# Gated cross-attention block with ternary squared-ReLU feed-forward and low-rank term

A Trainium2 kernel in raw Bass, and a series of changes to it. Each change is traced through the code, then its result is given.

The kernel runs layer norm, cross-attention with a residual, a second layer norm and a ternary squared-ReLU feed-forward with a low-rank term over `NS` slices of `TOK` tokens. Each engine has its own hand-ordered stream, and semaphores with running counts order every exchange between them. A head pass, a `Fori` loop and a last pass of `both` overlap the attention of slice `i` with the feed-forward of slice `f = i - 1`, and a tail finishes the last feed-forward. The tensor engine fills the banks of `ps_s`, `ps_t`, `ps_h` and `ps_o`; the scalar engine takes high parts and relus out of them and computes the exponentials, the vector engine takes low parts and residuals, and the Pool engine squares, normalises and adds. The banks and the `RING` slots of `relu` and `square` are reused, so waits protect readers as well as writers.

## The inputs

The reference program's inputs, by name, type and shape:

~~~text
x: float32 [2, 1024, 256]
ctx_768: float32 [2, 77, 192]
mask_BxS2_bk0: bool [2, 77]
g_xattn: float32 [1]
g_ffn: float32 [1]
L0_xattn_W_q: float32 [256, 512]
L0_xattn_W_k: float32 [192, 512]
L0_xattn_W_v: float32 [192, 512]
L0_xattn_W_o: float32 [512, 256]
L0_xattn_b_o: float32 [256]
L0_ffn_fast_b: float32 [16, 16]
L0_ffn_w_fc: float32 [1024, 256]
L0_ffn_w_proj: float32 [256, 1024]
L0_ffn_u: float32 [1024, 16]
L0_ffn_v: float32 [16, 256]
L0_ffn_gate: float32 []
~~~

## The kernel

This version passes the check below. Parts that the changes do not touch are left out, as marked.

~~~python
from contextlib import ExitStack
import concourse.bass as bass
from concourse import mybir
ALU = mybir.AluOpType
ACT = mybir.ActivationFunctionType
AX = mybir.AxisListType
F32 = mybir.dt.float32
F32R = mybir.dt.float32r
BF16 = mybir.dt.bfloat16
U8 = mybir.dt.uint8
P = 128
LN_EPS = 1e-5
SCALE_FLOOR = 1e-5
MASKED = -3.38e38
def block_kernel(nc, x, context, mask, g_xattn, g_ffn, w_q, w_k, w_v, w_o, b_o, fast_b, w_fc, w_proj,
                 u, v, gate, out):
    B, SEQ, D = x.shape
    J, C = context.shape[1:]
    INNER = w_q.shape[1]
    DH = 64
    HEADS = INNER // DH
    HID = w_fc.shape[0]
    RANK = u.shape[1]
    TT = 4
    TOK = TT * P
    NS = B * SEQ // TOK
    SPB = SEQ // TOK
    GROUPS = 4
    GP = P // GROUPS
    KD = D // P
    KI = INNER // P
    KH = HID // P
    HJ = HEADS * J
    HALF = HJ // 2
    BJ = B * J
    KC = (HJ + P - 1) // P
    CH = C // 2
    LASTROWS = HJ - (KC - 1) * P
    ATTN_SCALE = DH ** -0.5
    RING = 4
    ctx = ExitStack()
    with ctx:
        def sb(name, shape, dt=F32):
            return ctx.enter_context(nc.sbuf_tensor(name, shape, dt))
        def sem(name):
            return ctx.enter_context(nc.semaphore(name))
        with ExitStack() as passing:
            def early(name, shape, dt=F32):
                return passing.enter_context(nc.sbuf_tensor(name, shape, dt))
# ... lines 50 to 124 left out
        ps_s = ctx.enter_context(nc.psum_tensor("ps_s", [P, 2, 512], F32))
        ps_t = ctx.enter_context(nc.psum_tensor("ps_t", [P, 2, 512], F32))
        ps_h = ctx.enter_context(nc.psum_tensor("ps_h", [P, 2, 512], F32))
        ps_o = ctx.enter_context(nc.psum_tensor("ps_o", [P, 2, 512], F32))
# ... lines 129 to 163 left out
        PER_S = KC + 2 * KD
        assert KC == TT + 1
        def probs_fill(i, c):
            return KD + PER_S * i + c
        def ln1_fill(i, k):
            return KD + PER_S * i + KC + k
        def ln2_fill(i, k, last):
            return KD + PER_S * i + KC + k + (0 if last else KD)
# ... lines 172 to 176 left out
        A_BANKS = (7, 0, 1, 4, 5, 6, 7, 0)
        VO_BANKS = (2, 3, 4, 5, 4)
        SCORES0 = (ps_s, ps_o, ps_s, ps_o)
        POOL_SQUARES = (0, 1, 2, 4, 5, 6, 7)
        ACT_SQUARES = (3,)
        def squares_before(f, m):
            return len(POOL_SQUARES) * f + POOL_SQUARES.index(m)
        def batch(i):
            return i // SPB
        ATTN_OUT = (ps_s[:, 0], ps_s[:, 1], ps_o[:, 1], ps_s[:, 0])
        FFN_OUT = (ps_o[:, 0], ps_s[:, 1], ps_o[:, 0], ps_o[:, 1])
        FIRST_OUT = (ps_o[:, 0], ps_o[:, 1], ps_o[:, 0], ps_o[:, 1])
        LAST_Z = ps_s[:, 0]
        LAST_H = (ps_h[:, 0], ps_h[:, 1], ps_s[:, 1], ps_s[:, 0], ps_t[:, 0], ps_t[:, 1], ps_h[:, 0], ps_h[:, 1])
        LAST_DVE_RELUS = (1, 4)
        def wait_last_relu(engine, m):
            if m in LAST_DVE_RELUS:
                engine.wait_ge(dve_relu_done, LAST_DVE_RELUS.index(m) + 1)
            else:
                before = sum(n < m for n in LAST_DVE_RELUS)
                engine.wait_ge(relu_done, KH * (NS - 1) + m - before + 1)
        LAST_Y = (ps_o[:, 0], ps_o[:, 1], ps_s[:, 1], ps_s[:, 0])
        block = ctx.enter_context(nc.Block())
        @block.sync
        def _(sp):
# ... lines 202 to 218 left out
            for s in range(1, NS):
                sp.dma_start(x_sb[:, s].rearrange("p t d -> p (t d)"), x_dram[s]).then_inc(x_in[s], 16)
            with sp.Fori(0, NS - 1) as s:
                sp.wait_ge(y_added, TT * s + TT)
# ... lines 223 to 228 left out
        def _(pool):
            pool.memset(ident[:], 0.0).then_inc(consts_ready, 1)
            pool.wait_ge(consts_ready, 1)
            pool.affine_select(out=ident[:], in_=ident[:], compare_op=ALU.not_equal, fill=1.0, base=0,
# ... lines 233 to 247 left out
            def rstd2_step(i, part):
                pool.wait_ge(ln2_var, 2 * i + part + 1)
                tiles = LN2_PARTS[part]
                pool.tensor_tensor(rstd2[:, tiles], var2[:, tiles], minus_half[:, tiles], ALU.pow).then_inc(ln2_rstd, 1)
            def normalise(i, t):
                pool.wait_ge(inv_done, TT * i + t + 1)
                p3 = probs[:, t].rearrange("p (h j) -> p h j", h=HEADS)
                pool.tensor_tensor(p3, p3, inv_sum[:, t].unsqueeze(2).to_broadcast([P, HEADS, J]),
                                   ALU.mult).then_inc(p_ready, 1)
            def square_step(f, m, head=False):
                pool.wait_ge(relu_done, KH * f + m + 1)
                if not (head and m < RING):
                    pool.wait_ge(r2_lo_done, KH * f + m - RING + 1)
                pool.tensor_tensor(square[:, m % RING], relu[:, m % RING], relu[:, m % RING],
                                   ALU.mult).then_inc(square_done, 1)
            def add_step(f, t):
                pool.wait_ge(y_scaled_done, TT * f + t + 1)
                pool.tensor_tensor(x_sb[:, f, t], y_scaled[:, t % 2], x_sb[:, f, t], ALU.add).then_inc(y_added, 1)
            rstd1_step(0)
# ... lines 267 to 272 left out
            def below1_step(t):
                pool.wait_ge(scale1_done, 3)
                pool.tensor_scalar(below1[:, t], wfc_sb[:, t], scale1[:, t, 2:3], None, ALU.is_lt).then_inc(below1_done, 1)
            def below2_step(k):
                pool.wait_ge(scale2_done, 2)
                pool.tensor_scalar(below2[:, k], wproj_sb[:, k], scale2[:, k, 2:3], None, ALU.is_lt).then_inc(below2_done, 1)
            def above2_step(k):
                pool.tensor_scalar(above2[:], wproj_sb[:, k], scale2[:, k, 1:2], None, ALU.is_gt).then_inc(above2_done, 1)
# ... lines 281 to 298 left out
            def both(i, last=False, head=False):
                f = i - 1
                normalise(i, 0)
                square_step(f, 0, head)
                square_step(f, 1, head)
                normalise(i, 1)
                square_step(f, 2, head)
                normalise(i, 2)
                square_step(f, 4)
                square_step(f, 5)
                square_step(f, 6)
                if not last:
                    rstd1_step(i + 1)
                square_step(f, 7)
                add_step(f, 0)
                rstd2_step(i, 0)
                rstd2_step(i, 1)
                for t in range(1, TT):
                    add_step(f, t)
# ... lines 318 to 321 left out
            for m in range(0, KH, 2):
                wait_last_relu(pool, m)
                pool.wait_ge(r2_lo_done, KH * (NS - 1) + m - RING + 1)
                pool.tensor_tensor(square[:, m % RING], relu[:, m % RING], relu[:, m % RING],
                                   ALU.mult).then_inc(square_even_done, 1)
        @block.scalar
        def _(act):
# ... lines 329 to 331 left out
            def split_ln(fill, to):
                for k in range(KD):
                    split_hi(fill(k), ps_t[:, (1 + k) % 2], to[:, k])
            def split_probs(i, c):
                split_hi(probs_fill(i, c), *probs_views(c, pT_hi))
            def exp_heads(t):
# ... lines 338 to 346 left out
            def relu_step(f, m, head=False):
                act.wait_ge(h_filled, KH * f + m + 1)
                if m - RING in POOL_SQUARES:
                    act.wait_ge(square_done, squares_before(f, m - RING) + 1)
                elif m < RING and m + RING in POOL_SQUARES and not head:
                    act.wait_ge(square_done, squares_before(f - 1, m + RING) + 1)
                act.activation(relu[:, m % RING], ps_h[:, m % 2], ACT.Relu, scale=scale1[:, m, 0:1]).then_inc(relu_done, 1)
            def normalise_xn(i):
                act.wait_ge(shift1_done, i)
# ... lines 356 to 362 left out
            def square_full(f, m, head=False):
                act.wait_ge(relu_done, KH * f + m + 1)
                if not (head and m < RING):
                    act.wait_ge(r2_lo_done, KH * f + m - RING + 1)
                act.activation(square[:, m % RING], relu[:, m % RING], ACT.Square).then_inc(act_square_done, 1)
            def square_hi(f, m):
                act.wait_ge(relu_done, KH * f + m + 1)
                act.activation(r2_hi[:, m], relu[:, m % RING], ACT.Square).then_inc(r2_hi_done, 1)
            act.wait_ge(consts_ready, 2)
            act.activation(tanh_g[:, 0:1], minus_half[:, 0:1], ACT.Tanh)
# ... lines 373 to 424 left out
            act.wait_ge(bank0_filled, 1)
            act.activation(fbT[:], banks[0][0:RANK, 0:P], ACT.Identity).then_inc(fbT_ready, 1)
            vo_step(3)
            vo_step(4)
            split_probs(0, 0)
            act.activation(col_scale[:], banks[0][:, P:P + D], ACT.Identity).then_inc(col_ready, 1)
            split_probs(0, 1)
            act.wait_ge(bvT_filled, 1)
# ... lines 433 to 455 left out
            def both(i, last=False, head=False):
                f = i - 1
                if head:
                    split_ln(lambda k: ln2_fill(f, k, False), x2nT_hi)
                    exp_step(i, 0)
                    z_hi(f)
                else:
                    z_hi(f)
                    exp_step(i, 0)
                relu_step(f, 0, head)
                square_hi(f, 0)
                exp_step(i, 1)
                relu_step(f, 1, head)
                split_probs(i, 0)
                square_hi(f, 1)
                if head:
                    w2_step(0)
                    w2_step(1)
                relu_step(f, 2, head)
                exp_step(i, 2)
                square_hi(f, 2)
                relu_step(f, 3, head)
                square_hi(f, 3)
                square_full(f, 3, head)
                split_probs(i, 1)
                relu_step(f, 4)
                exp_step(i, 3)
                square_hi(f, 4)
                relu_step(f, 5)
                split_probs(i, 2)
                relu_step(f, 6)
                square_hi(f, 5)
                split_probs(i, 3)
                split_probs(i, 4)
                square_hi(f, 6)
                relu_step(f, 7)
                square_hi(f, 7)
                if not last:
                    normalise_xn(i + 1)
                    split_ln(lambda k: ln1_fill(i, k), xnT_hi)
                split_ln(lambda k: ln2_fill(i, k, last), x2nT_hi)
# ... lines 497 to 501 left out
            for m in range(KH):
                if m not in LAST_DVE_RELUS:
                    act.wait_ge(h_filled, KH * (NS - 1) + m + 1)
                    act.wait_ge(r2_lo_done, KH * (NS - 1) + m - RING + 1)
                    act.activation(relu[:, m % RING], LAST_H[m], ACT.Relu, scale=scale1[:, m, 0:1]).then_inc(relu_done, 1)
                wait_last_relu(act, m)
                act.activation(r2_hi[:, m], relu[:, m % RING], ACT.Square).then_inc(r2_hi_done, 1)
        @block.vector
        def _(dve):
            def settled():
                dve.wait_ge(ident_ready, 1)
            def ln1_stats_step(i, t):
                settled()
                dve.bn_stats(stats1[:, t], x_sb[:, i, t]).then_inc(ln1_stats, 1)
            def ln1_moments_step(i):
                dve.wait_ge(ln1_stats, TT * i + TT)
                settled()
                for t in range(TT):
                    last = dve.bn_aggr(moments1[:, t], stats1[:, t])
                last.then_inc(ln1_moments, 1)
                dve.wait_ge(ln1_moments, i + 1)
                dve.tensor_scalar(var1[:], moments1[:, :, 1], LN_EPS, None, ALU.add).then_inc(ln1_var, 1)
            def shift1_step(i):
                dve.wait_ge(ln1_rstd, i + 1)
                settled()
                dve.scalar_tensor_tensor(out=shift1[:], in0=moments1[:, :, 0], scalar=-1.0, in1=rstd1[:],
                                         op0=ALU.mult, op1=ALU.mult).then_inc(shift1_done, 1)
            def ln1_normalise():
                dve.wait_ge(ln1_rstd, 1)
                for t in range(TT):
                    last = dve.tensor_scalar(xn[:, t], x_sb[:, 0, t], moments1[:, t, 0:1], rstd1[:, t:t + 1],
                                             ALU.subtract, ALU.mult)
                last.then_inc(xn_ready, 1)
            def residual_add(i, t, at=ATTN_OUT):
                dve.wait_ge(o_filled, TT * i + t + 1)
                dve.tensor_tensor(x_sb[:, i, t], at[t][:, 0:D], x_sb[:, i, t], ALU.add).then_inc(x2_done, 1)
            def ln2_stats_step(i, t):
                dve.wait_ge(x2_done, TT * i + t + 1)
                settled()
                dve.bn_stats(stats2[:, t], x_sb[:, i, t]).then_inc(ln2_stats, 1)
            def ln2_moments_step(i, t):
                dve.wait_ge(ln2_stats, TT * i + t + 1)
                settled()
                dve.bn_aggr(moments2[:, t], stats2[:, t]).then_inc(ln2_moments, 1)
            def residual(i, t, at=ATTN_OUT):
                residual_add(i, t, at)
                ln2_stats_step(i, t)
                ln2_moments_step(i, t)
            def ln2_var_step(i, part):
                tiles = LN2_PARTS[part]
                dve.wait_ge(ln2_moments, TT * i + tiles.stop)
                dve.tensor_scalar(var2[:, tiles], moments2[:, tiles, 1], LN_EPS, None, ALU.add).then_inc(ln2_var, 1)
            def ln2_normalise(i, part):
                dve.wait_ge(ln2_rstd, 2 * i + part + 1)
                for t in range(LN2_PARTS[part].start, LN2_PARTS[part].stop):
                    last = dve.tensor_scalar(x2n[:, t], x_sb[:, i, t], moments2[:, t, 0:1], rstd2[:, t:t + 1],
                                             ALU.subtract, ALU.mult)
                last.then_inc(x2n_ready, 1)
            def split_lo(f, ps, hi, lo):
                dve.wait_ge(t_hi_done, f + 1)
                dve.tensor_tensor(lo, ps, hi.bitcast(F32), ALU.subtract).then_inc(t_lo_done, 1)
            def split_probs(i, c):
                ps, hi = probs_views(c, pT_hi)
                split_lo(probs_fill(i, c), ps, hi, probs_views(c, pT_lo)[1])
            def split_xn(i, k):
                split_lo(ln1_fill(i, k), ps_t[:, (1 + k) % 2], xnT_hi[:, k], xnT_lo[:, k])
            def split_x2n(i, k, last=False):
                split_lo(ln2_fill(i, k, last), ps_t[:, (1 + k) % 2], x2nT_hi[:, k], x2nT_lo[:, k])
            heads4 = ps_s[:, :, 0:HALF].rearrange("p b (h j) -> p b h j", h=HEADS // 2)
            def shift_step(i, t):
                dve.wait_ge(s_filled, TT * i + t + 1)
                dve.tensor_reduce(neg_max[:, t], heads4, AX.X, ALU.max, negate=True).then_inc(max_done, 1)
                dve.wait_ge(max_done, TT * i + t + 1)
                shift = neg_max[:, t].rearrange("p (b h) -> p b h", b=2).unsqueeze(3).to_broadcast([P, 2, HEADS // 2, J])
                dve.tensor_tensor(probs[:, t].rearrange("p (b h j) -> p b h j", b=2, h=HEADS // 2), heads4, shift,
                                  ALU.add).then_inc(shifted, 1)
            def sum_step(i, t):
                dve.wait_ge(exp_done, TT * i + t + 1)
                dve.tensor_reduce(row_sum[:, t], probs[:, t].rearrange("p (h j) -> p h j", h=HEADS), AX.X,
                                  ALU.add).then_inc(sum_done, 1)
                dve.wait_ge(sum_done, TT * (i - 1) + t + 1)
                dve.reciprocal(inv_sum[:, t], row_sum[:, t]).then_inc(inv_done, 1)
            def normalise_last(i):
                dve.wait_ge(inv_done, TT * i + TT)
                p3 = probs[:, TT - 1].rearrange("p (h j) -> p h j", h=HEADS)
                dve.tensor_tensor(p3, p3, inv_sum[:, TT - 1].unsqueeze(2).to_broadcast([P, HEADS, J]),
                                  ALU.mult).then_inc(p_last_ready, 1)
            def z_lo(f, to=ps_h[:, 1]):
                dve.wait_ge(z_hi_done, f + 1)
                rows = slice(2 * GP, 3 * GP)
                dve.tensor_tensor(z[rows], to[rows], z[rows].bitcast(F32), ALU.subtract).then_inc(z_ready, 1)
            def split_square(f, m):
                if m in POOL_SQUARES:
                    dve.wait_ge(square_done, squares_before(f, m) + 1)
                else:
                    dve.wait_ge(act_square_done, len(ACT_SQUARES) * f + ACT_SQUARES.index(m) + 1)
                dve.wait_ge(r2_hi_done, KH * f + m + 1)
                dve.tensor_tensor(r2_lo[:, m], square[:, m % RING], r2_hi[:, m].bitcast(F32),
                                  ALU.subtract).then_inc(r2_lo_done, 1)
            def y_step(f, t, head=False):
                dve.wait_ge(y_filled, TT * f + t + 1)
                if not (head and t < 2):
                    dve.wait_ge(y_added, TT * f + t - 1)
                dve.tensor_tensor(y_scaled[:, t % 2], FFN_OUT[t][:, 0:D], col_scale[:],
                                  ALU.mult).then_inc(y_scaled_done, 1)
            def a_split(n):
                c, m = divmod(n, KD)
                dve.wait_ge(a_hi_done, n + 1)
                view = [a[:, m, :, 2 * c * J:2 * (c + 1) * J].rearrange("p b (h j) -> p h b j", h=2) for a in (a_lo, a_hi)]
                dve.tensor_tensor(view[0], banks[A_BANKS[n]][:, 0:2 * BJ].rearrange("p (h b j) -> p h b j", h=2, b=B),
                                  view[1].bitcast(F32), ALU.subtract).then_inc(a_lo_done, 1)
            dve.wait_ge(x_in[0], 16)
            for t in range(TT):
                ln1_stats_step(0, t)
            ln1_moments_step(0)
            for n in range(3):
                a_split(n)
            ln1_normalise()
            for n in range(3, KD * KI):
                a_split(n)
            dve.tensor_copy(ident_bf[:], ident[:]).then_inc(ident_bf_ready, 1)
            dve.tensor_copy(select[:], ident[0:RANK, 0:GP].unsqueeze(1).to_broadcast([RANK, GROUPS, GP])).then_inc(select_ready, 1)
            for k in range(KD):
                split_lo(k, ps_t[:, (1 + k) % 2], xnT_hi[:, k], xnT_lo[:, k])
            dve.wait_ge(wfc_in, 16)
            dve.tensor_reduce(scale1[:, :, 0], wfc_sb[:], AX.X, ALU.add, apply_absolute_value=True).then_inc(scale1_done, 1)
            dve.wait_ge(scale1_done, 1)
            dve.tensor_scalar(scale1[:, :, 0], scale1[:, :, 0], 1.0 / D, SCALE_FLOOR, ALU.mult, ALU.max).then_inc(scale1_done, 1)
            dve.wait_ge(scale1_done, 2)
            dve.tensor_scalar(scale1[:, :, 1], scale1[:, :, 0], 0.5, None, ALU.mult)
            dve.tensor_scalar(scale1[:, :, 2], scale1[:, :, 0], -0.5, None, ALU.mult).then_inc(scale1_done, 1)
            def ternary1(t):
                dve.wait_ge(below1_done, t + 1)
                dve.scalar_tensor_tensor(out=tern1[:, t], in0=wfc_sb[:, t], scalar=scale1[:, t, 1:2], in1=below1[:, t],
                                         op0=ALU.is_gt, op1=ALU.subtract).then_inc(tern1_done, 1)
            def max_step(t):
                dve.wait_ge(s_filled, t + 1)
                heads = SCORES0[t][:, :, 0:HALF].rearrange("p b (h j) -> p b h j", h=HEADS // 2)
                dve.tensor_reduce(neg_max[:, t], heads, AX.X, ALU.max, negate=True).then_inc(max_done, 1)
            def inv_step(t):
                dve.wait_ge(exp_done, t + 1)
                dve.reciprocal(inv_sum[:, t], row_sum[:, t]).then_inc(inv_done, 1)
            def vo_step(n):
                dve.wait_ge(vo_hi_done, n + 1)
                dve.scalar_tensor_tensor(out=vo_lo[:, 2 * n:2 * n + 2],
                                         in0=banks[VO_BANKS[n]].rearrange("p (k d) -> p k d", k=2),
                                         scalar=tanh_g[:, 0:1], in1=vo_hi[:, 2 * n:2 * n + 2].bitcast(F32),
                                         op0=ALU.mult, op1=ALU.subtract).then_inc(vo_lo_done, 1)
            max_step(0)
            dve.wait_ge(abs2_done, KD)
            dve.tensor_scalar(scale2[:, :, 0], scale2[:, :, 0], 1.0 / HID, SCALE_FLOOR, ALU.mult, ALU.max).then_inc(scale2_done, 1)
            dve.wait_ge(scale2_done, 1)
            dve.tensor_scalar(scale2[:, :, 1], scale2[:, :, 0], 0.5, None, ALU.mult)
            dve.tensor_scalar(scale2[:, :, 2], scale2[:, :, 0], -0.5, None, ALU.mult).then_inc(scale2_done, 1)
            dve.reciprocal(inv_scale1[:], scale1[:, :, 0]).then_inc(scale1_done, 1)
            dve.wait_ge(scale1_done, 4)
            dve.wait_ge(lowrank_in, 48)
# ... lines 659 to 682 left out
            for s in range(1, NS):
                dve.wait_ge(x_in[s], 16)
            for t in range(TT):
                ln1_stats_step(1, t)
# ... lines 687 to 700 left out
            split_probs(0, 4)
            dve.wait_ge(below2_done, KD)
            dve.scalar_tensor_tensor(out=tern2[:, 1], in0=wproj_sb[:, 1], scalar=scale2[:, 1, 1:2], in1=below2[:, 1],
                                     op0=ALU.is_gt, op1=ALU.subtract).then_inc(tern2_half_ready, 1)
            def uT_split(n):
                dve.wait_ge(uT_hi_done, n + 1)
                rows = slice(GP, 2 * GP)
                dve.tensor_tensor(uT[rows, 4 * n:4 * n + 4], banks[4 + n][rows].rearrange("p (t n) -> p t n", t=4),
                                  uT[rows, 4 * n:4 * n + 4].bitcast(F32), ALU.subtract).then_inc(uT_ready, 1)
            residual_add(0, 0, FIRST_OUT)
            uT_split(0)
            ln2_stats_step(0, 0)
            residual_add(0, 1, FIRST_OUT)
            ln2_moments_step(0, 0)
            ln2_stats_step(0, 1)
            residual_add(0, 2, FIRST_OUT)
            ln2_moments_step(0, 1)
            ln2_stats_step(0, 2)
            split_xn(0, 0)
            ln2_moments_step(0, 2)
            split_xn(0, 1)
            ln2_var_step(0, 0)
            residual(0, 3, FIRST_OUT)
            ln2_var_step(0, 1)
            ln2_normalise(0, 0)
            ln2_normalise(0, 1)
            def both(i, last=False, head=False):
                f = i - 1
                if head:
                    shift_step(i, 0)
                    uT_split(1)
                    split_x2n(f, 0)
                    split_x2n(f, 1)
                else:
                    shift_step(i, 0)
                    z_lo(f)
                if not last:
                    ln1_stats_step(i + 1, 0)
                sum_step(i, 0)
                if head:
                    z_lo(f)
                shift_step(i, 1)
                if not last:
                    ln1_stats_step(i + 1, 1)
                    ln1_stats_step(i + 1, 2)
                split_square(f, 0)
                sum_step(i, 1)
                shift_step(i, 2)
                split_probs(i, 0)
                split_square(f, 1)
                sum_step(i, 2)
                if not last:
                    ln1_stats_step(i + 1, 3)
                shift_step(i, 3)
                split_probs(i, 1)
                split_square(f, 2)
                sum_step(i, 3)
                normalise_last(i)
                split_probs(i, 2)
                if not last:
                    ln1_moments_step(i + 1)
                split_square(f, 3)
                split_probs(i, 3)
                split_probs(i, 4)
                split_square(f, 4)
                split_square(f, 5)
                residual_add(i, 0)
                split_square(f, 6)
                ln2_stats_step(i, 0)
                if not last:
                    shift1_step(i + 1)
                ln2_moments_step(i, 0)
                residual_add(i, 1)
                split_square(f, 7)
                ln2_stats_step(i, 1)
                ln2_moments_step(i, 1)
                residual_add(i, 2)
                y_step(f, 0, head=head)
                ln2_stats_step(i, 2)
                ln2_moments_step(i, 2)
                ln2_var_step(i, 0)
                if not last:
                    split_xn(i, 0)
                    split_xn(i, 1)
                residual(i, 3)
# ... lines 786 to 790 left out
                split_x2n(i, 0, last)
                split_x2n(i, 1, last)
                y_step(f, 3)
            both(1, head=True)
            with dve.Fori(2, NS - 1) as i:
                both(i)
            both(NS - 1, last=True)
            f = NS - 1
            z_lo(f, LAST_Z)
            def last_relu(m):
                dve.wait_ge(h_filled, KH * f + m + 1)
                dve.tensor_scalar(relu[:, m % RING], LAST_H[m], scale1[:, m, 0:1], 0.0, ALU.mult,
                                  ALU.max).then_inc(dve_relu_done, 1)
            def last_square(m):
                wait_last_relu(dve, m)
                dve.tensor_tensor(square[:, m % RING], relu[:, m % RING], relu[:, m % RING],
                                  ALU.mult).then_inc(square_odd_done, 1)
            def last_split(m):
                dve.wait_ge(square_odd_done if m % 2 else square_even_done, m // 2 + 1)
                dve.wait_ge(r2_hi_done, KH * f + m + 1)
                dve.tensor_tensor(r2_lo[:, m], square[:, m % RING], r2_hi[:, m].bitcast(F32),
                                  ALU.subtract).then_inc(r2_lo_done, 1)
            last_relu(1)
            last_square(1)
            last_split(0)
            last_split(1)
            last_relu(4)
            last_square(3)
            last_split(2)
            last_split(3)
            last_square(5)
            last_split(4)
            last_split(5)
            last_square(7)
            last_split(6)
            last_split(7)
            for t in range(TT):
                if t == 0:
                    dve.wait_ge(y_added, TT * f)
                dve.wait_ge(y_filled, TT * f + t + 1)
                dve.tensor_tensor(y_scaled[:, t % 2], LAST_Y[t][:, 0:D], col_scale[:], ALU.mult).then_inc(y_scaled_done, 1)
                dve.wait_ge(y_scaled_done, TT * f + t + 1)
                dve.tensor_tensor(x_sb[:, f, t], y_scaled[:, t % 2], x_sb[:, f, t], ALU.add).then_inc(y_last_added, 1)
        @block.tensor
        def _(pe):
            pe.wait_ge(ident_ready, 1)
            for n in range(6):
                pe.transpose(banks[7][:, 0:P], ident[:], ident[:])
            pe.wait_ge(ctx_in, 16)
            for k in range(2):
                for b in range(B):
                    at = P * (B * k + b)
                    last = pe.transpose(banks[0][0:CH, at:at + J], ctx_sb[0:J, b, CH * k:CH * k + CH], ident[0:J, 0:J])
            last.then_inc(ctxT_filled, 1)
            def project_context(bank, w, c):
                for k in range(2):
                    last = pe.matmul(bank[:, 0:BJ], w[:, k, P * c:P * c + P], ctxT[:, k],
                                     start=(k == 0), stop=(k == 1))
                return last
            def transpose_ln(src, fill):
                for k in range(KD):
                    if fill(k) is not None:
                        pe.wait_ge(t_lo_done, fill(k) - 1)
                    for t in range(TT):
                        last = pe.transpose(ps_t[:, (1 + k) % 2, P * t:P * t + P], src[:, t, P * k:P * k + P], ident[:])
                    last.then_inc(t_filled, 1)
            def transpose_probs(i, c):
                if c < TT - 1:
                    pe.wait_ge(p_ready, (TT - 1) * i + c + 1)
                elif c == TT - 1:
                    pe.wait_ge(p_last_ready, i + 1)
                pe.wait_ge(t_lo_done, probs_fill(i, c) - {0: 0, 1: 2}.get(c, 1))
                for n in range(TT):
                    t, chunk = (c, n) if c < TT else (n, KC - 1)
                    rows = P if c < TT else LASTROWS
                    last = pe.transpose(ps_t[0:rows, c % 2, P * n:P * n + P], probs[:, t, P * chunk:P * chunk + rows],
                                        ident[:])
                last.then_inc(t_filled, 1)
            def scores(i, t, first=False, to=ps_s):
                if t == 0 and not first:
                    pe.wait_ge(x2_done, TT * i)
                    pe.wait_ge(y_scaled_done, TT * (i - 2) + 2)
                elif not first:
                    pe.wait_ge(shifted, TT * (i - 1) + t)
                for half in range(2):
                    cols = slice(HALF * half, HALF * half + HALF)
                    ps = to[:, half, 0:HALF]
                    pe.matmul(ps, ones_bf[:], mask_bias[:, batch(i), cols], start=True, stop=False)
                    for k in range(KD):
                        hi, lo = xnT_hi[:, k, P * t:P * t + P], xnT_lo[:, k, P * t:P * t + P]
                        pe.matmul(ps, hi, a_hi[:, k, batch(i), cols], start=False, stop=False)
                        pe.matmul(ps, hi, a_lo[:, k, batch(i), cols], start=False, stop=False)
                        last = pe.matmul(ps, lo, a_hi[:, k, batch(i), cols], start=False, stop=(k == KD - 1))
                last.then_inc(s_filled, 1)
            def attend(i, t, head=False, first=False):
                if first:
                    if t >= 2:
                        pe.wait_ge(x2_done, t - 1)
                elif t == 0:
                    pe.wait_ge(shifted, TT * i)
                elif t == 2 and head:
                    pe.wait_ge(w2T_ready, 2)
                elif t == 2:
                    pe.wait_ge(y_scaled_done, TT * (i - 1))
                elif t == 3:
                    pe.wait_ge(x2_done, TT * i + 1)
                ps = (FIRST_OUT if first else ATTN_OUT)[t][:, 0:D]
                pe.wait_ge(t_lo_done, probs_fill(i, t) + 1)
                for c in range(KC):
                    if t == 0 and c == KC - 1:
                        pe.wait_ge(t_lo_done, probs_fill(i, c) + 1)
                    rows = P if c < KC - 1 else LASTROWS
                    hi, lo = pT_hi[0:rows, c, P * t:P * t + P], pT_lo[0:rows, c, P * t:P * t + P]
                    at = batch(i) * KC + c
                    pe.matmul(ps, hi, vo_hi[0:rows, at], start=(c == 0), stop=False)
                    pe.matmul(ps, hi, vo_lo[0:rows, at], start=False, stop=False)
                    last = pe.matmul(ps, lo, vo_hi[0:rows, at], start=False, stop=(c == KC - 1))
                last.then_inc(o_filled, 1)
            def low_rank(f, to=ps_h[:, 1]):
                for k, hi in ((0, True), (0, False), (1, False), (1, True)):
                    if hi:
                        last = pe.matmul(to, bvT[:, k], x2nT_hi[:, k], start=(k == 0), stop=(k == 1))
                    else:
                        pe.matmul(to[0:3 * GP], bvT[:, k, 0:3 * GP], x2nT_lo[:, k], start=False, stop=False)
                last.then_inc(z_filled, 1)
            def hidden_main(f, m, to=None):
                ps = ps_h[:, m % 2] if to is None else to
                for k in range(KD):
                    pe.matmul(ps, w1T[:, k, m], x2nT_hi[:, k], start=(k == 0), stop=False)
                    pe.matmul(ps, w1T[:, k, m], x2nT_lo[:, k], start=False, stop=False)
            def hidden_low(m, to=None):
                pe.matmul(ps_h[:, m % 2] if to is None else to, uT[:, m], z[:], start=False, stop=True).then_inc(h_filled, 1)
            def hidden(f, m):
                if m == 1:
                    pe.wait_ge(z_ready, f + 1)
                else:
                    pe.wait_ge(relu_done, KH * f + m - 1)
                hidden_main(f, m)
                hidden_low(m)
            def project_out(f, t, head=False, tiles=range(KH)):
                if tiles[0] == 0:
                    if head and t == 0:
                        pe.wait_ge(w2T_ready, 1)
                    elif t == 0:
                        pe.wait_ge(y_scaled_done, TT * f - 1)
                    elif t == 2:
                        pe.wait_ge(y_scaled_done, TT * f + 1)
                    else:
                        pe.wait_ge(x2_done, TT * (f + 1) + {1: 2, 3: 3}[t])
                ps = FFN_OUT[t][:, 0:D]
                for m in tiles:
                    if t == 0:
                        pe.wait_ge(r2_lo_done, KH * f + m + 1)
                    pe.matmul(ps, r2_hi[:, m, P * t:P * t + P], w2T[:, m], start=(m == 0), stop=False)
                    out_mm = pe.matmul(ps, r2_lo[:, m, P * t:P * t + P], w2T[:, m],
                                       start=False, stop=(m == KH - 1))
                if tiles[-1] == KH - 1:
                    out_mm.then_inc(y_filled, 1)
# ... lines 949 to 979 left out
            for n in range(2):
# ... lines 981 to 983 left out
                last.then_inc(v_filled, 1)
            pe.wait_ge(a_lo_done, KD * KI)
            pe.wait_ge(t_lo_done, KD)
            pe.wait_ge(mask_ready, 1)
# ... lines 988 to 1014 left out
            value_out(3)
            pe.wait_ge(select_ready, 1)
            pe.wait_ge(lowrank_in, 48)
            pe.wait_ge(diag2_ready, 1)
# ... lines 1019 to 1031 left out
            last.then_inc(bvT_filled, 1)
            pe.wait_ge(ident_bf_ready, 1)
            pe.wait_ge(tern1_done, KH)
            pe.wait_ge(exp_done, 4)
# ... lines 1036 to 1052 left out
            attend(0, 0, first=True)
            pe.wait_ge(w1T_ready, 2)
            attend(0, 1, first=True)
            attend(0, 2, first=True)
            pe.wait_ge(xn_ready, 2)
            transpose_ln(xn, lambda k: ln1_fill(0, k))
            attend(0, 3, first=True)
            pe.wait_ge(col_ready, 1)
            pe.wait_ge(bvT_ready, 1)
            def transpose_w2():
                pe.wait_ge(tern2_ready, 1)
                pe.wait_ge(tern2_half_ready, 1)
                pe.wait_ge(x2_done, TT)
                t2 = tern2[:].rearrange("p k (q t) -> p k t q", t=KH)
                for n in range(2):
                    ps = ps_o[:, n].bitcast(BF16).rearrange("p (t d) -> p t d", t=4)
                    for q in range(4):
                        for k in range(KD):
                            last = pe.transpose(ps[:, q, P * k:P * k + P], t2[:, k, 4 * n + q], ident_bf[:])
                    last.then_inc(w2T_filled, 1)
            def both(i, last=False, head=False):
                f = i - 1
                pe.wait_ge(t_lo_done, ln1_fill(f, KD - 1) + 1)
                scores(i, 0, first=head)
                if head:
                    transpose_w2()
                    pe.wait_ge(x2n_ready, 2)
                    transpose_ln(x2n, lambda k: ln2_fill(0, k, False))
                    scores(i, 1)
                pe.wait_ge(t_lo_done, ln2_fill(f, KD - 1, False) + 1)
                if head:
                    pe.wait_ge(uT_ready, 2)
                else:
                    pe.wait_ge(relu_done, KH * f)
                low_rank(f)
                hidden_main(f, 0)
                if not head:
                    scores(i, 1)
                pe.wait_ge(z_ready, f + 1)
                hidden_low(0)
                hidden(f, 1)
                transpose_probs(i, 0)
                scores(i, 2)
                hidden(f, 2)
                hidden(f, 3)
                scores(i, 3)
                transpose_probs(i, 1)
                hidden(f, 4)
                hidden(f, 5)
                hidden(f, 6)
                transpose_probs(i, 2)
                hidden(f, 7)
                transpose_probs(i, 3)
                transpose_probs(i, 4)
                project_out(f, 0, head, tiles=range(0, 4))
                attend(i, 0, head)
                attend(i, 1)
                attend(i, 2)
                project_out(f, 0, tiles=range(4, KH))
                if not last:
                    pe.wait_ge(xn_ready, i + 2)
                    transpose_ln(xn, lambda k: ln1_fill(i, k))
                attend(i, 3)
                project_out(f, 1)
                project_out(f, 2)
                pe.wait_ge(x2n_ready, 2 * i + 2)
                transpose_ln(x2n, lambda k: ln2_fill(i, k, last))
                project_out(f, 3)
            both(1, head=True)
            with pe.Fori(2, NS - 1) as i:
                both(i)
            both(NS - 1, last=True)
            pe.wait_ge(t_lo_done, ln2_fill(NS - 1, KD - 1, True) + 1)
            f = NS - 1
            pe.wait_ge(y_scaled_done, TT * f - 2)
            low_rank(f, LAST_Z)
            pe.wait_ge(relu_done, KH * f)
            hidden_main(f, 0, LAST_H[0])
            hidden_main(f, 1, LAST_H[1])
            pe.wait_ge(z_ready, NS)
            hidden_low(0, LAST_H[0])
            hidden_low(1, LAST_H[1])
            for m in range(2, KH):
                if m >= 6:
                    wait_last_relu(pe, m - 6)
                hidden_main(f, m, LAST_H[m])
                hidden_low(m, LAST_H[m])
            def last_out(t, tiles):
                for m in tiles:
                    pe.wait_ge(r2_lo_done, KH * f + m + 1)
                    pe.matmul(LAST_Y[t][:, 0:D], r2_hi[:, m, P * t:P * t + P], w2T[:, m], start=(m == 0), stop=False)
                    last = pe.matmul(LAST_Y[t][:, 0:D], r2_lo[:, m, P * t:P * t + P], w2T[:, m],
                                     start=False, stop=(m == KH - 1))
                if tiles[-1] == KH - 1:
                    last.then_inc(y_filled, 1)
            pe.wait_ge(y_scaled_done, TT * f)
            for m in range(6):
                last_out(0, (m,))
                last_out(1, (m,))
            wait_last_relu(pe, 2)
            last_out(2, range(6))
            for t in range(3):
                last_out(t, range(6, KH))
            wait_last_relu(pe, 3)
            last_out(3, range(KH))
_INS = ['x', 'ctx_768', 'mask_BxS2_bk0', 'g_xattn', 'g_ffn', 'L0_xattn_W_q', 'L0_xattn_W_k', 'L0_xattn_W_v',
        'L0_xattn_W_o', 'L0_xattn_b_o', 'L0_ffn_fast_b', 'L0_ffn_w_fc', 'L0_ffn_w_proj', 'L0_ffn_u', 'L0_ffn_v',
        'L0_ffn_gate']
def kernel(**inputs):
    import numpy as _np
    import concourse.bacc as _bacc
    from concourse import mybir as _mybir
    from concourse.bass_utils import run_bass_kernel_spmd as _run
    nc = _bacc.Bacc("TRN2", target_bir_lowering=False, num_devices=1)
    arrays, args = {}, []
    for name in _INS:
# ... lines 1169 to 1172 left out
        args.append(nc.dram_tensor(f"in_{name}_dram", a.shape, _mybir.dt.from_np(a.dtype), kind="ExternalInput").ap())
    shape = inputs['x'].shape
    args.append(nc.dram_tensor("out_0_dram", shape, _mybir.dt.float32, kind="ExternalOutput").ap())
# ... lines 1176 to 1179 left out
~~~

## The check

Each version is built for the chip and then run in the instruction-level simulator with its race detector on. The run must end, and the outputs must be finite and agree with the reference within bounds. A version can fail by a data race (a PSUM bank conflict among them), a semaphore race, a deadlock, NaN or inf, wrong values, a read of memory that it has not written, or a refusal by the build. The simulator fills memory that was never written with NaN and refuses most reads of bytes that still belong to an earlier tile.

## Change 1, to the kernel above

~~~diff
--- before.py
+++ after.py
@@ -757,22 +757,24 @@
                 sum_step(i, 3)
                 normalise_last(i)
                 split_probs(i, 2)
+                split_square(f, 3)
+                split_square(f, 4)
+                split_probs(i, 3)
+                split_probs(i, 4)
+                split_square(f, 5)
+                residual_add(i, 0)
+                if not last:
+                    ln1_stats_step(i + 1, 3)
+                ln2_stats_step(i, 0)
+                split_square(f, 6)
                 if not last:
                     ln1_moments_step(i + 1)
-                split_square(f, 3)
-                split_probs(i, 3)
-                split_probs(i, 4)
-                split_square(f, 4)
-                split_square(f, 5)
-                residual_add(i, 0)
-                split_square(f, 6)
-                ln2_stats_step(i, 0)
-                if not last:
-                    shift1_step(i + 1)
                 ln2_moments_step(i, 0)
                 residual_add(i, 1)
                 split_square(f, 7)
                 ln2_stats_step(i, 1)
+                if not last:
+                    shift1_step(i + 1)
                 ln2_moments_step(i, 1)
                 residual_add(i, 2)
                 y_step(f, 0, head=head)
@@ -797,33 +799,17 @@
             both(NS - 1, last=True)
             f = NS - 1
             z_lo(f, LAST_Z)
-            def last_relu(m):
-                dve.wait_ge(h_filled, KH * f + m + 1)
-                dve.tensor_scalar(relu[:, m % RING], LAST_H[m], scale1[:, m, 0:1], 0.0, ALU.mult,
-                                  ALU.max).then_inc(dve_relu_done, 1)
-            def last_square(m):
-                wait_last_relu(dve, m)
-                dve.tensor_tensor(square[:, m % RING], relu[:, m % RING], relu[:, m % RING],
-                                  ALU.mult).then_inc(square_odd_done, 1)
-            def last_split(m):
-                dve.wait_ge(square_odd_done if m % 2 else square_even_done, m // 2 + 1)
+            for m in range(KH):
+                if m % 2 == 0:
+                    dve.wait_ge(square_even_done, m // 2 + 1)
+                else:
+                    dve.wait_ge(relu_done, KH * f + m + 1)
+                    dve.tensor_tensor(square[:, m % RING], relu[:, m % RING], relu[:, m % RING],
+                                      ALU.mult).then_inc(square_odd_done, 1)
+                    dve.wait_ge(square_odd_done, m // 2 + 1)
                 dve.wait_ge(r2_hi_done, KH * f + m + 1)
                 dve.tensor_tensor(r2_lo[:, m], square[:, m % RING], r2_hi[:, m].bitcast(F32),
                                   ALU.subtract).then_inc(r2_lo_done, 1)
-            last_relu(1)
-            last_square(1)
-            last_split(0)
-            last_split(1)
-            last_relu(4)
-            last_square(3)
-            last_split(2)
-            last_split(3)
-            last_square(5)
-            last_split(4)
-            last_split(5)
-            last_square(7)
-            last_split(6)
-            last_split(7)
             for t in range(TT):
                 if t == 0:
                     dve.wait_ge(y_added, TT * f)
@@ -834,13 +820,11 @@
         @block.tensor
         def _(pe):
             pe.wait_ge(ident_ready, 1)
-            for n in range(6):
-                pe.transpose(banks[7][:, 0:P], ident[:], ident[:])
             pe.wait_ge(ctx_in, 16)
             for k in range(2):
                 for b in range(B):
                     at = P * (B * k + b)
-                    last = pe.transpose(banks[0][0:CH, at:at + J], ctx_sb[0:J, b, CH * k:CH * k + CH], ident[0:J, 0:J])
+                    last = pe.transpose(banks[0][0:CH, at:at + P], ctx_sb[:, b, CH * k:CH * k + CH], ident[:])
             last.then_inc(ctxT_filled, 1)
             def project_context(bank, w, c):
                 for k in range(2):
~~~

The change reorders vector steps in `both`, adds an `ln1_stats_step(i + 1, 3)` call, replaces the final vector relu/square/split sequence with a loop, and widens the context transposes to `P` rows. Two things are to be checked: whether every final `relu` tile is still produced and every `dve_relu_done` wait met, and whether `ln1_moments_step` waits for every `ln1_stats` increment covering the `stats1` it reads.

The deleted `last_relu(1)` and `last_relu(4)` wrote `relu` tiles 1 and 4 and carried `.then_inc(dve_relu_done, 1)`. The scalar tail still skips those tiles under `if m not in LAST_DVE_RELUS` and waits at m = 1 for `dve_relu_done` of 1. The new vector loop only squares and splits, so the tail would stall. The vector queue gets there only after `both(NS - 1, last=True)`, behind an earlier fault.

In `both(1, head=True)`, slices 0 and 1 have left `ln1_stats` at 8. Tiles 0 to 3 of slice 2 make it 12, and the added `ln1_stats_step(i + 1, 3)` rewrites `stats1[:, 3]` for 13. `ln1_moments_step(2)` waits for 12, which the first write of tile 3 already met. The other waits between, on `x2_done`, `ident_ready`, `square_done` and `r2_hi_done`, cover no vector instruction after `residual_add(i, 0)`.

`dve.bn_aggr(moments1[:, t], stats1[:, t])` at t = 3 thus reads an unordered write, a data race. The values do not change: the repeat stores the statistics of the same `x_sb` tile again, with five vector instructions between it and that read.

Verdict: it fails with a data race.

Result: the version failed with a data race.

~~~text
RaceCondition: Single-core race (core 0)
READ(stats1) without proper synchronization with prior op WRITE(stats1) which is DVE instruction #137, but this READ is only synchronized with DVE instructions through #136.
Prior Instruction I-980 : DVE BNStats wait:S[ident_ready]>=1 out=[dt.float32@stats1_set+18:[[24, 128], [1, 6]]] in=[dt.float32@x_sb_set+2816:[[4096, 128], [1, 256]]]  update:S[ln1_stats]++1
Current Instruction I-992 : DVE BNStatsAggregate out=[dt.float32@moments1_set+6:[[8, 128], [1, 2]]] in=[dt.float32@stats1_set+18:[[24, 128], [1, 6]]]  update:S[ln1_moments]++1
~~~

## Change 2, to the kernel above

~~~diff
--- before.py
+++ after.py
@@ -1086,7 +1086,9 @@
                     pe.wait_ge(relu_done, KH * f)
                 low_rank(f)
                 hidden_main(f, 0)
-                if not head:
+                if head:
+                    transpose_w2()
+                else:
                     scores(i, 1)
                 pe.wait_ge(z_ready, f + 1)
                 hidden_low(0)
@@ -1106,9 +1108,11 @@
                 transpose_probs(i, 4)
                 project_out(f, 0, head, tiles=range(0, 4))
                 attend(i, 0, head)
+                project_out(f, 0, tiles=range(4, 5))
                 attend(i, 1)
+                project_out(f, 0, tiles=range(5, 7))
                 attend(i, 2)
-                project_out(f, 0, tiles=range(4, KH))
+                project_out(f, 0, tiles=range(7, KH))
                 if not last:
                     pe.wait_ge(xn_ready, i + 2)
                     transpose_ln(xn, lambda k: ln1_fill(i, k))
@@ -1124,7 +1128,6 @@
             both(NS - 1, last=True)
             pe.wait_ge(t_lo_done, ln2_fill(NS - 1, KD - 1, True) + 1)
             f = NS - 1
-            pe.wait_ge(y_scaled_done, TT * f - 2)
             low_rank(f, LAST_Z)
             pe.wait_ge(relu_done, KH * f)
             hidden_main(f, 0, LAST_H[0])
@@ -1134,7 +1137,7 @@
             hidden_low(1, LAST_H[1])
             for m in range(2, KH):
                 if m >= 6:
-                    wait_last_relu(pe, m - 6)
+                    pe.wait_ge(relu_done, KH * f + m - 5)
                 hidden_main(f, m, LAST_H[m])
                 hidden_low(m, LAST_H[m])
             def last_out(t, tiles):
@@ -1149,11 +1152,11 @@
             for m in range(6):
                 last_out(0, (m,))
                 last_out(1, (m,))
-            wait_last_relu(pe, 2)
+            pe.wait_ge(relu_done, KH * f + 3)
             last_out(2, range(6))
             for t in range(3):
                 last_out(t, range(6, KH))
-            wait_last_relu(pe, 3)
+            pe.wait_ge(relu_done, KH * f + 4)
             last_out(3, range(KH))
 _INS = ['x', 'ctx_768', 'mask_BxS2_bk0', 'g_xattn', 'g_ffn', 'L0_xattn_W_q', 'L0_xattn_W_k', 'L0_xattn_W_v',
         'L0_xattn_W_o', 'L0_xattn_b_o', 'L0_ffn_fast_b', 'L0_ffn_w_fc', 'L0_ffn_w_proj', 'L0_ffn_u', 'L0_ffn_v',
~~~

The change adds a `transpose_w2()` call after the head's `hidden_main(f, 0)`, interleaves `project_out(f, 0)` with `attend`, removes one `y_scaled_done` wait and puts `relu_done` counts in place of the tensor engine's `wait_last_relu`. Two things are to be checked: whether `relu_done` at `KH * f + 2` implies `last_relu(1)` has read `ps_h[:, 1]`, and whether `w2_step` reads `ps_o` only after every `transpose_w2()` write.

The scalar tail's m = 1 iteration is `wait_last_relu(act, 1)`, a wait for `dve_relu_done` of 1, and the square into `r2_hi`; the relu of m = 2 comes after it. It skips m = 1 and 4, so its first two `relu_done` increments belong to m = 0 and m = 2. The count `KH * f + 2` before tile 7 therefore comes after `last_relu(1)` has finished with `ps_h[:, 1]`. Count 1 frees `ps_h[:, 0]` for tile 6, counts 3 and 4 each ask for one more than the `wait_last_relu` they replace, and six increments exist against the largest need of 4.

The second `transpose_w2()` sits before `hidden_low(0)`, whose increment makes `h_filled` 1. `relu_step(f, 0, head)` waits for it and precedes both `w2_step` calls on the scalar queue. Tensor matmuls complete in order, so `ps_o` holds its final contents when read.

The split `project_out(f, 0)` keeps one `start` at m = 0 in `ps_o[:, 0]`, while the `attend` calls between use `ps_s[:, 0]`, `ps_s[:, 1]` and `ps_o[:, 1]`. Tile 6 needs `split_square(f, 6)`, behind `residual_add(i, 0)`; tile 7's split follows `residual_add(i, 1)`. The `attend` feeding each is already issued, so no circle forms. The dropped wait guarded `ps_s[:, 1]`, which the tail first writes at m = 2 behind `pe.wait_ge(z_ready, NS)`; `z_lo(f, LAST_Z)` raises that count after every `y_step` of `both`.

Verdict: it passes the check.

Result: the version passed the check.

## Change 3, to the kernel above

~~~diff
--- before.py
+++ after.py
@@ -1080,9 +1080,7 @@
                     transpose_ln(x2n, lambda k: ln2_fill(0, k, False))
                     scores(i, 1)
                 pe.wait_ge(t_lo_done, ln2_fill(f, KD - 1, False) + 1)
-                if head:
-                    pe.wait_ge(uT_ready, 2)
-                else:
+                if not head:
                     pe.wait_ge(relu_done, KH * f)
                 low_rank(f)
                 hidden_main(f, 0)
~~~

The change removes the tensor engine's `uT_ready` wait ahead of the head's `low_rank(f)`, leaving the `t_lo_done` wait in front of it. Two things are to be checked: whether `t_lo_done` at `ln2_fill(f, KD - 1, False) + 1` implies `uT_split(1)` has finished reading its bank before `low_rank` writes `ps_h[:, 1]`, and whether `hidden_low` reads `uT` only after both `uT_split` writes.

In the head pass the vector queue reads `shift_step(i, 0)`, `uT_split(1)`, `split_x2n(f, 0)`, `split_x2n(f, 1)`. With KD of 2 and KC of 5, `ln2_fill(0, 1, False)` is 2 + 5 + 1 + 2 = 10, so the remaining wait asks for 11, the increment that `split_x2n(f, 1)` makes on completion. The Trainium skill's page "PSUM — Partial Sum Buffer" calls the VectorE queue strict FIFO, and its VectorE page says that an instruction whose PSUM input starts in another quadrant than the last PSUM input starts only when every earlier Vector instruction has finished. `uT_split(1)` reads from partition `GP`, which is 32, and `split_x2n(f, 0)` from partition 0. `uT_split(1)` stands two instructions earlier, so its read of `banks[4 + n]` is over before `low_rank(f)` writes `ps_h[:, 1]`.

`hidden_low(0)` is the first printed tensor read of `uT`, and `pe.wait_ge(z_ready, f + 1)` stands in front of it. That count of 1 comes from the head's `z_lo(f)`, which follows `sum_step(i, 0)` and so lies behind both `uT_split(0)` and `uT_split(1)` on the same queue. Each split had itself waited for `uT_hi_done` of n + 1, so the scalar engine's part of `uT` is covered as well.

Verdict: it passes the check.

Result: the version passed the check.
